# A change to a kernel

A Trainium2 kernel in raw Bass. Each change is traced through the code before it is run; then its result is given, and at the end why.

## The inputs

From the reference program:

~~~python
kernel_name = 'mk_gnn_ffn_d2_gnn_r8_99e1e2'
~~~

The reference program's inputs, by name, type and shape:

~~~text
x: float32 [1250, 512]
src: int32 [20000]
dst: int32 [20000]
L0_gnn_W: float32 [512, 1536]
L0_ffn_gate_w: float32 [512, 8]
L0_ffn_w1: float32 [8, 512, 256]
L0_ffn_w2: float32 [8, 256, 256]
L0_ffn_w3: float32 [8, 256, 512]
L0_ffn_n1: float32 [8, 256]
L0_ffn_n2: float32 [8, 256]
L1_gnn_W: float32 [512, 512]
L1_gnn_b: float32 [512]
L1_gnn_gamma: float32 [512]
L1_gnn_beta: float32 [512]
L1_ffn_w_gating: float32 [512, 6]
L1_ffn_gamma: float32 [512]
L1_ffn_w1: float32 [6, 512, 256]
L1_ffn_w2: float32 [6, 256, 512]
~~~

## The kernel

This version passes the check below. Parts that the changes do not touch are left out, as marked.

~~~python
from contextlib import ExitStack
import concourse.bass as bass
from concourse import mybir
F32 = mybir.dt.float32
BF16 = mybir.dt.bfloat16
I32 = mybir.dt.int32
U32 = mybir.dt.uint32
U16 = mybir.dt.uint16
ALU = mybir.AluOpType
ACT = mybir.ActivationFunctionType
X_AXIS = mybir.AxisListType.X
N, E = 1250, 20000
P, T = 125, 10
D, C = 512, 4
HEADS, DH = 8, 64
EP, ET = 125, 160
HALF = N // 2
SHIFT = 12
WIN = 20
GEN_WIN = 32
GROUP = 4
NEG = -1.0e30
BIG = 10000.0
TM = 128
# ... lines 25 to 28 left out
LANES = 3
LN_EPS, RMS_EPS, GATE_EPS = 1e-5, 1e-6, 1e-9
assert E == EP * ET and N == P * T and MT0 % LANES == 0 and MT1 % LANES == 0
assert WIN * EP < 2 ** SHIFT and GEN_WIN * EP < 2 ** SHIFT and ET % GEN_WIN == 0
PIECES = ((0, 512), (512, 1024), (1024, N))
TPIECES = ((0, 4), (4, 8), (8, 10))
KPIECES = ((0, 417), (417, 834), (834, N))
PAIRS = HEADS // 2
UNITS = T * PAIRS
BLOCKS = 5
ACT_BLOCKS, DVE_BLOCKS = (0, 1, 3), (2, 4)
def turned_ring():
    order = []
    for u in range(UNITS + 2):
        if u >= 2:
            order.append(("out", u - 2, 0))
        if u < UNITS:
            order += [("block", u, b) for b in range(BLOCKS)]
    return order
RING = turned_ring()
RING_AT = {entry: n for n, entry in enumerate(RING)}
def above_zero(eng, sem, value):
    if not (isinstance(value, int) and value <= 0):
        eng.wait_ge(sem, value)
def gnn_moe_kernel(nc, x, src, dst, L0_gnn_W, L0_ffn_gate_w, L0_ffn_w1, L0_ffn_w2, L0_ffn_w3,
                   L0_ffn_n1, L0_ffn_n2, L1_gnn_W, L1_gnn_b, L1_gnn_gamma, L1_gnn_beta,
                   L1_ffn_w_gating, L1_ffn_gamma, L1_ffn_w1, L1_ffn_w2, out):
    counts_d = nc.dram_tensor("counts_d", (N, N), F32).ap()
    logs_d = nc.dram_tensor("logs_d", (N, N), F32).ap()
    slots0_d = nc.dram_tensor("slots0_d", (MT0 * TM, D), F32).ap()
    slots1_d = nc.dram_tensor("slots1_d", (MT1 * TM, D), F32).ap()
    made0_d = nc.dram_tensor("made0_d", (MT0 * TM, D), F32).ap()
    made1_d = nc.dram_tensor("made1_d", (MT1 * TM, D), F32).ap()
    with ExitStack() as ctx:
        def sb(name, shape, dt=F32):
            return ctx.enter_context(nc.sbuf_tensor(name, shape, dt))
        def sem(name):
            return ctx.enter_context(nc.semaphore(name))
        X = sb("X", [P, T, D])
        XN = sb("XN", [P, T, D])
        XT = sb("XT", [128, C, N])
        R_W = sb("R_W", [128, 6144])
        R_B = sb("R_B", [128, 22500])
        R_A = sb("R_A", [128, 7680])
        Wqkv = R_W[:, :].rearrange("p (c n) -> p c n", c=C)
        QT = R_B[:, 0:5000].rearrange("p (j n) -> p j n", j=4)
        KT = R_B[:, 5000:10000].rearrange("p (j n) -> p j n", j=4)
        LNB = [R_B[0:P, 10000 + 1250 * b:10000 + 1250 * b + N] for b in range(2)]
        SC = [[R_A[0:P, 1250 * (2 * b + h):1250 * (2 * b + h) + N] for h in range(2)] for b in range(2)]
        PT = [R_W[0:P, 2 * N * b:2 * N * b + 2 * N].rearrange("p (j n) -> p j n", j=2 * T) for b in range(2)]
        OT = [R_W[:, 4 * N + P * b:4 * N + P * b + P] for b in range(2)]
# ... lines 80 to 91 left out
        CT = R_A[0:P, 1900:1900 + N]
# ... lines 93 to 105 left out
        WG = R_W[:, 4096:6144].rearrange("p (c n) -> p c n", c=C)
        def lane(off, n):
            return [R_A[:, 2560 * k + off:2560 * k + off + n] for k in range(LANES)]
        xs, xsT, act1, h1n, h2n, hT, ys = (lane(0, 512), lane(512, 512), lane(1024, 256), lane(1280, 256),
                                           lane(1536, 256), lane(1792, 256), lane(2048, 512))
        CS_A = XT[0:P, :, :]
        CS_B = XN[:, :, :].rearrange("p i d -> p (i d)")[:, 0:C * N].rearrange("p (i n) -> p i n", i=C)
        CS_C = R_B[0:P, 10000:10000 + (T - 2 * C) * N].rearrange("p (i n) -> p i n", i=T - 2 * C)
        counts_of = [part[:, i, :] for part, n in ((CS_A, C), (CS_B, C), (CS_C, T - 2 * C)) for i in range(n)]
        HS = [R_B[0:P, 12544 + D * i:12544 + D * i + D] for i in range(T)]
        BIAS, GAMMA, BETA = (R_B[:, 6144 + 512 * k:6656 + 512 * k] for k in range(3))
        AGG = [R_A[0:P, 512 * k:512 * k + 512] for k in range(2)]
        AGT = [R_A[:, 1024 + 512 * k:1536 + 512 * k].rearrange("p (c n) -> p c n", c=C) for k in range(2)]
        HG = [R_A[0:P, 2048 + 512 * k:2560 + 512 * k] for k in range(2)]
        XM = [R_W[0:P, D * i:D * i + D] for i in range(8)] + [R_A[0:P, 3072 + D * k:3072 + D * k + D] for k in range(2)]
# ... lines 121 to 125 left out
        count_rows = [R_B[0:P, 14308 + N * k:14308 + N * k + N] for k in range(5)]
        ident = sb("ident", [128, 128])
        zeros_b = sb("zeros_b", [1, 640], BF16)
        tile_off = sb("tile_off", [128, T])
# ... lines 130 to 139 left out
        neg_max = sb("neg_max", [P, 4])
# ... lines 141 to 146 left out
        before = sb("before", [128, 128])
# ... lines 148 to 168 left out
        ps = ctx.enter_context(nc.psum_tensor("ps", [128, 8 * 512], F32))
        def bank(b, rows=128, cols=512, off=0):
            return ps[0:rows, 512 * b + off:512 * b + off + cols]
# ... lines 172 to 192 left out
        def S(n):
            return s[n]
        block = ctx.enter_context(nc.Block())
# ... lines 196 to 202 left out
        def _(sp):
# ... lines 204 to 212 left out
            def store_counts(b):
                sp.wait_ge(S("ct_moved"), 3 * b + 3)
                sp.dma_start(counts_d[:, bass.ds(b * P, P)].rearrange("(i p) d -> p i d", p=P),
                             stage).then_inc(S("counts_out"), 16)
                sp.wait_ge(S("lnct_moved"), 3 * b + 3)
                sp.dma_start(logs_d[:, bass.ds(b * P, P)].rearrange("(i p) d -> p i d", p=P),
                             ln_stage).then_inc(S("logs_out"), 16)
            with sp.Fori(0, T) as b:
                store_counts(b)
            def load_logs(i):
                if i > 1:
                    sp.wait_ge(S("z_made"), 6 * PAIRS * (i - 1))
                sp.dma_start(LNB[i % 2], logs_d[i * P:i * P + P, :]).then_inc(logs_in[i % 2], 16)
# ... lines 226 to 239 left out
            for i in range(4, T):
                load_logs(i)
            sp.wait_ge(S("x_added"), T * HEADS)
            for e in range(E0):
                sp.dma_start(W1E[:, e, :].rearrange("p (c n) -> p c n", c=C),
# ... lines 245 to 252 left out
                def load(t, k, wait):
                    if wait is not None:
                        sp.wait_ge(turned, wait)
                    sp.dma_start(xs[k][:, :], slots[bass.ds(t * TM, TM), :]).then_inc(ins[k], 16)
                def store(t, k, g):
                    sp.wait_ge(moved, g * LANES + k + 1)
                    sp.dma_start(made[bass.ds(t * TM, TM), :], ys[k][:, :]).then_inc(outs[k], 16)
# ... lines 260 to 274 left out
            def load_counts():
                sp.dma_start(CS_B, counts_d[C * P:2 * C * P, :].rearrange("(i p) d -> p i d", p=P))\
                  .then_inc(S("counts_in"), 16)
# ... lines 278 to 303 left out
        def _(pe):
            pe.wait_ge(S("consts"), 1)
            pe.wait_ge(S("idx_step"), 5)
            for k in range(3):
                for r in range(2):
                    ins = pe.transpose(bank(6, EP, 80, (2 * k + r) * 80), idx_f[:, k, EP * r:EP * r + EP],
                                       ident[0:80, 0:80])
            ins.then_inc(S("idx_turned"), 1)
            pe.wait_ge(S("diag_made"), 4)
# ... lines 313 to 315 left out
            for k in range(2):
                ins = pe.matmul(bank(7, 1, T, 320 + 16 * k), spans[:, 6 + k:7 + k], ident[0:T, 0:T],
                                start=True, stop=True)
            ins.then_inc(S("ctl_sums"), 1)
            pe.wait_ge(S("ctl_ready"), 1)
            all_hold = pe.value_load(ctl[0:1, T:T + 1], min_val=0, max_val=1)
            def count_group(g0, buf, hot, free, first=False, last=False):
                for k in range(GROUP):
                    pe.wait_ge(hot, g0 + k + 1)
                    a, z = first and k == 0, last and k == GROUP - 1
                    pe.matmul(bank(2 * buf, P, 512), oh_dst[:, k, :], oh_src[:, k, 0:512], start=a, stop=z,
                              skip_group_check=True)
                    pe.matmul(bank(2 * buf + 1, P, HALF - 512), oh_dst[:, k, :], oh_src[:, k, 512:HALF],
                              start=a, stop=z, skip_group_check=True).then_inc(free, 1)
            def count_window(g0, tiles, buf, *sems):
                count_group(g0, buf, *sems, first=True)
                with pe.Fori(1, tiles // GROUP - 1) as k:
                    count_group(g0 + k * GROUP, buf, *sems)
                count_group(g0 + (tiles - GROUP), buf, *sems, last=True)
            def turn_counts(b):
                for sourced, source, turned, moved in ((S("ct_made"), CT, S("ct_turned"), S("ct_moved")),
                                                       (S("lnct_made"), lnCT, S("lnct_turned"), S("lnct_moved"))):
                    pe.wait_ge(sourced, b + 1)
                    if source is CT:
                        above_zero(pe, S("lnct_moved"), 3 * b)
                    else:
                        pe.wait_ge(S("ct_moved"), 3 * b + 3)
                    for q, (a, z) in enumerate(TPIECES):
                        for i in range(a, z):
                            ins = pe.transpose(bank(4 + q, P, P, (i - a) * P), source[:, i * P:i * P + P],
                                               ident[0:P, 0:P])
                        ins.then_inc(turned, 1)
            def fast_block(b, buf, after):
                above_zero(pe, S("packed_out"), b - 1)
                count_window(b * WIN, WIN, buf, S("hot"), S("slots_free"))
                if after is not None:
                    turn_counts(after)
# ... lines 353 to 360 left out
            with pe.Else():
                pe.nop().then_inc(S("gen_free"), GROUP)
                def general_block(b):
                    for w in range(ET // GEN_WIN):
                        above_zero(pe, S("gen_step"), b * (ET // GEN_WIN) + w)
                        count_window(b * ET + w * GEN_WIN, GEN_WIN, 0, S("gen_hot"), S("gen_free"))
                    turn_counts(b)
# ... lines 368 to 371 left out
            def route(i, n_exp):
                for c in range(C):
                    ins = pe.matmul(bank(2, P, n_exp, 8 * i), XT[:, c, i * P:i * P + P],
                                    gate_w[:, c, 0:n_exp], start=c == 0, stop=c == C - 1,
                                    skip_group_check=True)
                return ins
            def turn_rows(made0, n0, source, n_exp=0):
                for i in range(T):
                    pe.wait_ge(S("xn_made"), made0 + i + 1)
                    above_zero(pe, S("xt_moved"), n0 + i - 1 if i > 1 else n0)
                    for c in range(C):
                        ins = pe.transpose(bank(i % 2, 128, P, c * P), source[i][:, c * 128:c * 128 + 128],
                                           ident[0:P, 0:P])
                    ins.then_inc(S("xt_turned"), 1)
                    if n_exp and i:
                        pe.wait_ge(S("xt_moved"), n0 + i)
                        route(i - 1, n_exp)
# ... lines 389 to 394 left out
            for part in (1, 0):
                for j in range(4):
                    for q, (a, z) in enumerate(PIECES):
                        above_zero(pe, S("qk_moved"), n - 3)
                        for c in range(C):
                            w = part * D + j * 128
# ... lines 401 to 404 left out
            for i in range(T):
                above_zero(pe, S("v_moved"), i - 1)
                for c in range(C):
                    ins = pe.matmul(bank(i % 2, P), XT[:, c, i * P:i * P + P], Wqkv[:, c, 2 * D:3 * D],
                                    start=c == 0, stop=c == C - 1)
                ins.then_inc(S("v_turned"), 1)
            pe.wait_ge(S("v_moved"), T)
            pe.wait_ge(S("qk_moved"), 24)
            def release_ring(n):
                if n < 0:
                    return
                kind, u, b = RING[n]
                if kind == "out":
                    pe.wait_ge(S("x_added"), 2 * u + 2)
                elif b in ACT_BLOCKS:
                    pe.wait_ge(S("pt_moved_a"), 3 * u + ACT_BLOCKS.index(b) + 1)
                else:
                    pe.wait_ge(S("pt_moved_v"), 2 * u + DVE_BLOCKS.index(b) + 1)
            def scores(u):
                i, j = u // PAIRS, u % PAIRS
                for t, (a, z) in enumerate(KPIECES):
                    g = 3 * u + t
                    for h in range(2):
                        r = DH * h
                        above_zero(pe, S("z_made"), 2 * (g - 2) + h + 1 if g > 1 else 0)
                        pe.matmul(bank(2 * h + g % 2, P, z - a), QT[r:r + DH, j, i * P:i * P + P],
                                  KT[r:r + DH, j, a:z], start=True, stop=True).then_inc(S("s_made"), 1)
            def turn_weights(u):
                for b in range(BLOCKS):
                    n = RING_AT["block", u, b]
                    pe.wait_ge(S("p_made"), 2 * u + 2)
                    release_ring(n - 3)
                    for k in range(4):
                        kt, h = 2 * b + k // 2, k % 2
                        ins = pe.transpose(bank(4 + n % 3, P, P, k * P), SC[u % 2][h][:, kt * P:kt * P + P],
                                           ident[0:P, 0:P])
                    ins.then_inc(S("p_turned"), 1)
            def weigh_values(u):
                j = u % PAIRS
                above_zero(pe, S("ot_moved"), u)
                for kt in range(T):
                    if kt % 2 == 0:
                        release_ring(RING_AT["block", u, kt // 2])
                    for h in range(2):
                        r = DH * h
                        ins = pe.matmul(ps[r:r + DH, 512 * 7:512 * 7 + P],
                                        XN[:, kt, (2 * j + h) * DH:(2 * j + h) * DH + DH], PT[u % 2][:, 2 * kt + h, :],
                                        start=kt == 0, stop=kt == T - 1)
                ins.then_inc(S("o_made"), 1)
            def turn_output(u):
                n = RING_AT["out", u, 0]
                pe.wait_ge(S("ot_moved"), u + 1)
                release_ring(n - 3)
                pe.transpose(bank(4 + n % 3, P, 128), OT[u % 2], ident[:, :]).then_inc(S("ot_turned"), 1)
            scores(0)
            for u in range(UNITS + 2):
                if u + 1 < UNITS:
                    scores(u + 1)
                if u >= 2:
                    turn_output(u - 2)
                if u < UNITS:
                    turn_weights(u)
                if 1 <= u <= UNITS:
                    weigh_values(u - 1)
            pe.wait_ge(S("x_added"), T * HEADS)
            def rank(mask_sem, mask_v, m, made):
                pe.wait_ge(mask_sem, mask_v)
                pe.matmul(bank(3, P, 8 * T), before[0:P, 0:P], m, start=True, stop=True)
                pe.matmul(bank(3, 128, 8 * T, 128), ones[0:P, :], m, start=True, stop=True,
                          skip_group_check=True).then_inc(made, 1)
            pe.wait_ge(S("gate_in"), 16)
            turn_rows(T, T, normed, E0)
# ... lines 477 to 481 left out
            def turn_lane(k, bk, source, n, turned, rows_=TM):
                for c in range(n):
                    ins = pe.transpose(bank(bk, 128, rows_, c * rows_), source[:, c * 128:c * 128 + 128],
                                       ident[0:rows_, 0:rows_])
                ins.then_inc(turned, 1)
            def expert_product(k, bk, lhs, weights, e, n, width, made):
                for c in range(n):
                    ins = pe.matmul(bank(bk, TM, width), lhs[:, c * TM:c * TM + TM],
                                    weights.rearrange("p e n -> p (e n)")[:, bass.ds(e * (n * width) + c * width, width)],
                                    start=c == 0, stop=c == n - 1)
                ins.then_inc(made, 1)
# ... lines 493 to 526 left out
            def project(j):
                b = j % 2
                pe.wait_ge(S("agg_moved"), j + 1)
                above_zero(pe, S("agt_moved"), j - 1)
                for c in range(C):
                    ins = pe.transpose(bank(2 + b, 128, P, c * P), AGG[b][:, c * 128:c * 128 + 128],
                                       ident[0:P, 0:P])
                ins.then_inc(S("agg_turned"), 1)
                pe.wait_ge(S("agt_moved"), j + 1)
                above_zero(pe, S("hg_biased"), j - 1)
                for c in range(C):
                    ins = pe.matmul(bank(4 + b, P), AGT[b][:, c, 0:P], WG[:, c, :], start=c == 0, stop=c == C - 1)
                ins.then_inc(S("hg_made"), 1)
            for j in range(T):
                above_zero(pe, S("agg_moved"), j - 1)
                for i in range(T):
                    ins = pe.matmul(bank(j % 2, P), counts_of[i][:, j * P:j * P + P], HS[i],
# ... lines 544 to 575 left out
            with pe.Fori(1, MT1 // LANES) as g:
                mix1(g, True)
        @block.scalar
        def _(act):
            act.wait_ge(S("ctl_ready"), 1)
            all_hold = act.value_load(ctl[0:1, T:T + 1], min_val=0, max_val=1)
            def move_packed(b, buf):
                act.wait_ge(S("slots_free"), b * WIN + (WIN + GROUP))
                above_zero(act, S("unpacked_out"), b)
                act.activation(packed, ps[0:P, 1024 * buf:1024 * buf + HALF], ACT.Copy)\
                   .then_inc(S("packed_out"), 1)
            def counts_and_logs(b):
                act.wait_ge(S("unpacked_out"), b + 1)
                above_zero(act, S("lnct_turned"), 3 * b)
                act.activation(CT, unpacked, ACT.Copy, accum_out=deg_in[:, bass.ds(b, 1)])\
                   .then_inc(S("ct_made"), 1)
                act.wait_ge(S("max_made"), b + 1)
                act.activation(lnCT, lnCT, ACT.Ln).then_inc(S("ln_made"), 1)
                above_zero(act, S("counts_out"), b * 16)
                for q, (a, z) in enumerate(TPIECES):
                    act.wait_ge(S("ct_turned"), 3 * b + q + 1)
                    act.activation(stage[:, a:z, :],
                                   bank(4 + q, P, (z - a) * P).rearrange("p (i n) -> p i n", n=P), ACT.Copy)\
                       .then_inc(S("ct_moved"), 1)
                above_zero(act, S("logs_out"), b * 16)
                for q, (a, z) in enumerate(TPIECES):
                    act.wait_ge(S("lnct_turned"), 3 * b + q + 1)
                    act.activation(ln_stage[:, a:z, :],
# ... lines 604 to 622 left out
            def move_rows(n0):
                for i in range(T):
                    act.wait_ge(S("xt_turned"), n0 + i + 1)
                    act.activation(XT[:, :, i * P:i * P + P],
                                   bank(i % 2, 128, C * P).rearrange("p (c n) -> p c n", c=C), ACT.Copy)\
                       .then_inc(S("xt_moved"), 1)
# ... lines 629 to 631 left out
            for part in (1, 0):
                for j in range(4):
                    for q, (a, z) in enumerate(PIECES):
                        act.wait_ge(S("qk_made"), n + 1)
                        act.activation((KT if part else QT)[:, j, a:z], bank(2 + n % 4, 128, z - a), ACT.Copy,
                                       scale=1.0 if part else DH ** -0.5).then_inc(S("qk_moved"), 1)
                        n += 1
            def exponential(u, h):
                act.wait_ge(S("z_made"), 6 * u + 5 + h)
                act.activation(SC[u % 2][h], SC[u % 2][h], ACT.Exp, bias=neg_max[:, 2 * (u % 2) + h:2 * (u % 2) + h + 1],
                               scale=-1.0, accum_out=den[:, 2 * (u % 2) + h:2 * (u % 2) + h + 1])\
                   .then_inc(S("p_made"), 1)
            def move_block(u, b):
                act.wait_ge(S("p_turned"), BLOCKS * u + b + 1)
                above_zero(act, S("o_made"), u - 1)
                act.activation(PT[u % 2][:, 4 * b:4 * b + 4, :],
                               bank(4 + RING_AT["block", u, b] % 3, P, 4 * P).rearrange("p (i n) -> p i n", n=P),
                               ACT.Copy).then_inc(S("pt_moved_a"), 1)
            def move_output(u):
                act.wait_ge(S("o_made"), u + 1)
                above_zero(act, S("ot_turned"), u - 1)
                act.activation(OT[u % 2], bank(7, 128, P), ACT.Copy).then_inc(S("ot_moved"), 1)
            exponential(0, 0)
            exponential(0, 1)
            for u in range(UNITS + 1):
                if u < UNITS:
                    for b in ACT_BLOCKS:
                        move_block(u, b)
                if u + 1 < UNITS:
                    exponential(u + 1, 0)
                    exponential(u + 1, 1)
                if u >= 1:
                    move_output(u - 1)
            move_rows(T)
            act.wait_ge(S("gate_step"), 1)
            act.activation(gates[:, 0, :], gates[:, 0, :], ACT.Exp).then_inc(S("gate_exp"), 1)
            def mix0(g):
                lanes_ = range(LANES)
                for k in lanes_:
                    act.wait_ge(S("xs_turned"), g * LANES + k + 1)
                    act.activation(xsT[k], bank(2 * k), ACT.Copy).then_inc(S("xs_moved"), 1)
                for k in lanes_:
                    act.wait_ge(S("h1_made"), g * LANES + k + 1)
# ... lines 675 to 700 left out
            def mix1(g):
                lanes_ = range(LANES)
                for k in lanes_:
                    act.wait_ge(S("z_turned"), g * LANES + k + 1)
                    act.activation(xsT[k], bank(2 * k), ACT.Copy).then_inc(S("z_moved"), 1)
                for k in lanes_:
                    act.wait_ge(S("hh_made"), g * LANES + k + 1)
                    act.activation(act1[k], bank(2 * k + 1, TM, H1), ACT.Gelu).then_inc(S("gg_made"), 1)
                for k in lanes_:
                    act.wait_ge(S("gg_turned"), g * LANES + k + 1)
                    act.activation(hT[k], bank(2 * k, 128, 256), ACT.Copy).then_inc(S("gg_moved"), 1)
            with act.Fori(0, MT1 // LANES) as g:
                mix1(g)
        @block.gpsimd
        def _(pool):
            c = [0]
            def link(ins):
                c[0] += 1
                ins.then_inc(S("pool_chain"), 1)
                pool.wait_ge(S("pool_chain"), c[0])
            pool.memset(zero_rows, 0.0).then_inc(S("zero_made"), 1)
            pool.memset(ident[:, :], 0.0)
            pool.memset(ones[:, :], 1.0)
            pool.memset(half_pow[:, :], -0.5)
# ... lines 725 to 736 left out
            pool.affine_select(out=before[:, :], in_=ones[:, :], compare_op=ALU.is_gt, fill=0.0, base=0,
                               pattern=[[1, 128]], channel_multiplier=-1)
            pool.affine_select(out=ident[:, :], in_=ident[:, :], compare_op=ALU.not_equal, fill=1.0, base=0,
                               pattern=[[-1, 128]], channel_multiplier=1).then_inc(S("consts"), 1)
            def rstd_all(waited, n, eps, made):
                pool.wait_ge(waited, n)
                link(pool.tensor_scalar(rstd[0:P, :], mv[0:P, :, 1], 1.0, eps, ALU.mult, ALU.add))
                pool.tensor_tensor(rstd[0:P, :], rstd[0:P, :], half_pow[0:P, :], ALU.pow).then_inc(made, 1)
# ... lines 745 to 749 left out
            for k in range(K0):
                for i in range(T):
                    pool.indirect_dma_start(slots0_d, bass.IndirectOffsetOnAxis(ap=slot[:, k, i:i + 1], axis=0),
                                            XN[:, i, :], None).then_inc(S("rows_out"), 16)
            pool.wait_ge(S("deg_out_made"), T)
            link(pool.tensor_scalar(inv_in[:, :], deg_in[:, :], 1.0, None, ALU.max))
# ... lines 756 to 758 left out
            def inverse_rms(n, step, made, k):
                pool.wait_ge(step, n)
                pool.tensor_tensor(rms[:, k:k + 1], ssum[:, k:k + 1], half_pow[:, 0:1], ALU.pow).then_inc(made, 1)
# ... lines 762 to 769 left out
            def rstd_tile(waited, n, i, scale, made):
                r = rstd[0:P, i:i + 1]
                pool.wait_ge(waited, n)
                link(pool.tensor_scalar(r, mv[0:P, i, 1:2], 1.0, LN_EPS, ALU.mult, ALU.add))
                if scale is None:
                    pool.tensor_tensor(r, r, half_pow[0:P, 0:1], ALU.pow).then_inc(made, 1)
                else:
                    link(pool.tensor_tensor(r, r, half_pow[0:P, 0:1], ALU.pow))
                    pool.tensor_tensor(r, r, scale, ALU.mult).then_inc(made, 1)
# ... lines 779 to 786 left out
            def next_norms(j):
                rstd_tile(S("ln_stat"), 3 * T + 2 * j + 1, j, None, S("ln_rstd"))
                rstd_tile(S("ln_stat"), 3 * T + 2 * j + 2, j, None, S("ln_rstd"))
# ... lines 790 to 797 left out
            for i in range(T):
                pool.indirect_dma_start(slots1_d, bass.IndirectOffsetOnAxis(ap=slot[:, 0, i:i + 1], axis=0),
                                        XN[:, i, :], None).then_inc(S("rows1_out"), 16)
            for k in range(LANES):
                pool.wait_ge(yy_out[k], 16 * (MT1 // LANES))
# ... lines 803 to 808 left out
        def _(dve):
            c = [0]
            def link(ins):
                c[0] += 1
                ins.then_inc(S("dve_chain"), 1)
                dve.wait_ge(S("dve_chain"), c[0])
# ... lines 815 to 837 left out
            def step(ins, n):
                ins.then_inc(S("span_step"), 1)
                dve.wait_ge(S("span_step"), n)
# ... lines 841 to 855 left out
            def row_stats(source, i):
                link(dve.bn_stats(stats[0:P, i, :], source[:, i, :]))
                dve.bn_aggr(mv[0:P, i, :], stats[0:P, i, :]).then_inc(S("ln_stat"), 1)
            def layer_norm_stats(source):
                for i in range(T):
                    row_stats(source, i)
            def layer_norm_rows(n, source, scale=None):
                dve.wait_ge(S("ln_rstd"), n)
                for i in range(T):
                    if scale is None:
                        dve.tensor_scalar(XN[:, i, :], source[:, i, :], mv[0:P, i, 0:1], rstd[0:P, i:i + 1],
                                          ALU.subtract, ALU.mult).then_inc(S("xn_made"), 1)
                    else:
                        link(dve.tensor_scalar(XN[:, i, :], source[:, i, :], mv[0:P, i, 0:1], rstd[0:P, i:i + 1],
                                               ALU.subtract, ALU.mult))
                        scale(i)
# ... lines 872 to 876 left out
            def unpack(b, source_sem, source_n):
                dve.wait_ge(source_sem, source_n)
                above_zero(dve, S("ct_made"), b)
                dve.tensor_scalar(unpacked[:, 0:HALF], packed, 2 ** SHIFT - 1, None, ALU.bitwise_and)
                dve.tensor_scalar(unpacked[:, HALF:N], packed, SHIFT, None, ALU.logical_shift_right)\
                   .then_inc(S("unpacked_out"), 1)
            def floor_one(b):
                dve.wait_ge(S("ct_made"), b + 1)
                dve.tensor_scalar(lnCT, CT, 1.0, None, ALU.max).then_inc(S("max_made"), 1)
                dve.tensor_scalar(penalty, CT, 0.5, NEG, ALU.is_lt, ALU.mult).then_inc(S("pen_made"), 1)
            def log_counts(b):
                dve.wait_ge(S("ln_made"), b + 1)
                dve.wait_ge(S("pen_made"), b + 1)
                dve.tensor_tensor(lnCT, lnCT, penalty, ALU.add).then_inc(S("lnct_made"), 1)
            def hot_group(g0, w0, hot, free):
                for k in range(GROUP):
                    dve.wait_ge(free, g0 + k + 1)
                    dve.tensor_scalar(oh_dst[:, k, :], iota_dst, win[:, 0, w0 + k:w0 + k + 1], None, ALU.is_equal)
                    dve.tensor_scalar(oh_src[:, k, :], iota_src, win[:, 1, w0 + k:w0 + k + 1],
                                      win[:, 2, w0 + k:w0 + k + 1], ALU.is_equal, ALU.mult).then_inc(hot, 1)
            def make_window(b, start, tiles, made, n):
                off = tile_off[0:EP, bass.ds(b, 1)] if not isinstance(b, int) else tile_off[0:EP, b:b + 1]
                dve.tensor_scalar(win[:, 0, 0:tiles], idxT[:, 0, bass.ds(start, tiles)], off, None, ALU.subtract)
                dve.tensor_copy(win[:, 1:3, 0:tiles], idxT[:, 1:3, bass.ds(start, tiles)]).then_inc(made, 1)
                dve.wait_ge(made, n)
            def fast_block(b, after):
                start = dve.value_load(ctl[0:1, bass.ds(b, 1)], min_val=0, max_val=ET - WIN)
                above_zero(dve, S("hot"), b * WIN)
                make_window(b, start, WIN, S("win_made"), b + 1)
                for w0 in range(0, WIN, GROUP):
                    hot_group(b * WIN + w0, w0, S("hot"), S("slots_free"))
                    if after is not None and w0 == 0:
                        unpack(after, S("packed_out"), after + 1)
                    if after is not None and w0 == 8:
                        floor_one(after)
                    if after is not None and w0 == 16:
                        log_counts(after)
# ... lines 914 to 921 left out
            with dve.Else():
                NW = ET // GEN_WIN
# ... lines 924 to 932 left out
                        def gstep(ins, n):
                            ins.then_inc(S("gen_fold"), 1)
                            dve.wait_ge(S("gen_fold"), gs + n)
# ... lines 936 to 951 left out
            for i in range(T):
                dve.wait_ge(S("v_turned"), i + 1)
                if i == 0:
                    dve.wait_ge(S("xt_turned"), T)
                dve.tensor_copy(XN[:, i, :], bank(i % 2, P)).then_inc(S("v_moved"), 1)
            dve.wait_ge(S("lnct_moved"), 3 * T)
            def negate_scores(u, t):
                i, j = u // PAIRS, u % PAIRS
                a, z = KPIECES[t]
                g = 3 * u + t
                if t == 0:
                    if j == 0:
                        dve.wait_ge(logs_in[i % 2], 16 * (i // 2) + 16)
                    above_zero(dve, S("p_turned"), BLOCKS * (u - 1))
                for h in range(2):
                    dve.wait_ge(S("s_made"), 2 * g + h + 1)
                    least = neg_max[:, 2 * (u % 2) + h:2 * (u % 2) + h + 1]
                    if t:
                        dve.wait_ge(S("z_made"), 2 * (g - 1) + h + 1)
                    dve.tensor_tensor_reduce(SC[u % 2][h][:, a:z], bank(2 * h + g % 2, P, z - a), LNB[i % 2][:, a:z],
                                             -1.0, least if t else 3.0e38, ALU.add, ALU.min, least)\
                       .then_inc(S("z_made"), 1)
            def move_block(u, b):
                dve.wait_ge(S("p_turned"), BLOCKS * u + b + 1)
                above_zero(dve, S("o_made"), u - 1)
                dve.tensor_copy(PT[u % 2][:, 4 * b:4 * b + 4, :],
                                bank(4 + RING_AT["block", u, b] % 3, P, 4 * P).rearrange("p (i n) -> p i n", n=P))\
                   .then_inc(S("pt_moved_v"), 1)
            def inverse_den(u):
                two = slice(2 * (u % 2), 2 * (u % 2) + 2)
                dve.wait_ge(S("p_made"), 2 * u + 2)
                above_zero(dve, S("x_added"), 2 * (u - 1))
                dve.reciprocal(rden[:, two], den[:, two]).then_inc(S("rden_made"), 1)
                dve.wait_ge(S("rden_made"), 2 * u + 1)
                dve.scalar_tensor_tensor(rden[:, two], neg_max[:, two], -0.1 * NEG, rden[:, two],
                                         ALU.is_lt, ALU.mult).then_inc(S("rden_made"), 1)
            def add_output(u):
                i, j = u // PAIRS, u % PAIRS
                n = RING_AT["out", u, 0]
                dve.wait_ge(S("ot_turned"), u + 1)
                dve.wait_ge(S("rden_made"), 2 * u + 2)
                for h in range(2):
                    xa = X[:, i, (2 * j + h) * DH:(2 * j + h) * DH + DH]
                    dve.scalar_tensor_tensor(xa, bank(4 + n % 3, P, DH, h * DH),
                                             rden[:, 2 * (u % 2) + h:2 * (u % 2) + h + 1], xa,
                                             ALU.mult, ALU.add).then_inc(S("x_added"), 1)
            def out_degree(i):
                dve.wait_ge(count_rows_in[i % 5], 16 * (i // 5) + 16)
                dve.tensor_reduce(deg_out[:, i:i + 1], count_rows[i % 5], X_AXIS, ALU.add)\
                   .then_inc(S("deg_out_made"), 1)
            dve.wait_ge(S("counts_out"), 16 * T)
            for t in range(3):
                negate_scores(0, t)
            for u in range(UNITS + 2):
                if u + 1 < UNITS:
                    negate_scores(u + 1, 0)
                if u >= 2:
                    add_output(u - 2)
                if u < UNITS:
                    inverse_den(u)
                if u + 1 < UNITS:
                    negate_scores(u + 1, 1)
                if u < UNITS:
                    move_block(u, DVE_BLOCKS[0])
                if u + 1 < UNITS:
                    negate_scores(u + 1, 2)
                if u < UNITS:
                    move_block(u, DVE_BLOCKS[1])
                if u < T:
                    out_degree(u)
                elif u % PAIRS == 2 and u >= T + PAIRS:
                    for i in (range(u // PAIRS) if u == T + PAIRS else (u // PAIRS - 1,)):
                        dve.wait_ge(S("x_added"), (i + 1) * HEADS)
                        row_stats(X, i)
            dve.wait_ge(S("x_added"), T * HEADS)
            def two_best():
                for i in range(T):
                    ins = dve.max(top[:, i, :], logits[:, i, :])
                link(ins)
                for i in range(T):
                    ins = dve.max_index(top_i[:, i, :], top[:, i, :], logits[:, i, :])
                link(ins)
# ... lines 1034 to 1051 left out
            def slots_of(masks, tiles, experts, made):
# ... lines 1053 to 1066 left out
                link(dve.tensor_tensor(place[0:P, :, :], place[0:P, :, :],
                                       cnt[0:P, 3:4, :].to_broadcast([P, T, 8]), ALU.add))
                for k, m in enumerate(masks):
                    link(dve.tensor_tensor(logits[:, :, :], m, place[0:P, :, :], ALU.mult))
                    link(dve.tensor_reduce(slot_f[:, k, :], logits[:, :, :], X_AXIS, ALU.add))
# ... lines 1072 to 1081 left out
            def mix0(g):
# ... lines 1083 to 1113 left out
                for k in lanes_:
                    n = g * LANES + k + 1
                    dve.wait_ge(S("y_made"), n)
                    above_zero(dve, y_out[k], g * 16)
                    dve.tensor_copy(ys[k], bank(2 * k + 1)).then_inc(S("y_moved"), 1)
            mix0(0)
            with dve.Fori(1, MT0 // LANES) as g:
                mix0(g)
            def add_rows(i, n, gate, nth):
                dve.scalar_tensor_tensor(X[:, i, :], rows[n], gate, X[:, i, :],
                                         ALU.mult, ALU.add).then_inc(S("rows_added"), 1)
                dve.wait_ge(S("rows_added"), nth)
            def rows_over_root(i):
                dve.wait_ge(S("ln_rstd"), 2 + i + 1)
                dve.tensor_scalar(HS[i], X[:, i, :], mv[0:P, i, 0:1], rstd[0:P, i:i + 1],
                                  ALU.subtract, ALU.mult).then_inc(S("hs_made"), 1)
# ... lines 1130 to 1139 left out
            def finish(j):
                b = j % 2
                dve.wait_ge(S("hg_made"), j + 1)
                dve.tensor_tensor(HG[b], bank(4 + b, P), BIAS[0:P, :], ALU.add).then_inc(S("hg_biased"), 1)
                dve.wait_ge(S("hg_biased"), j + 1)
                link(dve.bn_stats(stats[0:P, j, :], HG[b]))
                dve.bn_aggr(mv[0:P, j, :], stats[0:P, j, :]).then_inc(S("hg_stat"), 1)
                dve.wait_ge(S("hg_stat"), j + 1)
                dve.wait_ge(S("hg_rstd"), j + 1)
                link(dve.tensor_scalar(HG[b], HG[b], mv[0:P, j, 0:1], rstd[0:P, j:j + 1], ALU.subtract, ALU.mult))
                link(dve.tensor_tensor(HG[b], HG[b], GAMMA[0:P, :], ALU.mult))
                dve.tensor_tensor(HG[b], HG[b], BETA[0:P, :], ALU.add).then_inc(S("hg_shift"), 1)
            def add_layer(j):
                dve.wait_ge(S("hg_gelu"), j + 1)
                link(dve.tensor_tensor(X[:, j, :], X[:, j, :], HG[j % 2], ALU.add))
                row_stats(X, j)
                dve.wait_ge(S("ln_rstd"), 2 + T + 2 * j + 1)
                dve.tensor_scalar(XM[j], X[:, j, :], mv[0:P, j, 0:1], rstd[0:P, j:j + 1],
                                  ALU.subtract, ALU.mult).then_inc(S("xn_made"), 1)
                dve.wait_ge(S("xn_made"), 2 * T + j + 1)
                link(dve.bn_stats(stats[0:P, j, :], XM[j]))
                dve.bn_aggr(mv[0:P, j, :], stats[0:P, j, :]).then_inc(S("ln_stat"), 1)
# ... lines 1162 to 1177 left out
            for i in range(T):
                link(dve.tensor_scalar(XN[:, i, :], XM[i], mv[0:P, i, 0:1], rstd[0:P, i:i + 1],
                                       ALU.subtract, ALU.mult))
                dve.tensor_tensor(XN[:, i, :], XN[:, i, :], GAM1[0:P, :], ALU.mult).then_inc(S("xn_made"), 1)
            dve.wait_ge(S("log1_made"), 1)
            link(dve.memset(logits[:, :, :], -3.0e38))
# ... lines 1184 to 1208 left out
            def mix1(g):
                for k in range(LANES):
                    dve.wait_ge(S("yy_made"), g * LANES + k + 1)
                    above_zero(dve, yy_out[k], g * 16)
                    dve.tensor_copy(ys[k], bank(2 * k + 1)).then_inc(S("yy_moved"), 1)
# ... lines 1214 to 1220 left out
_INS = ["x", "src", "dst", "L0_gnn_W", "L0_ffn_gate_w", "L0_ffn_w1", "L0_ffn_w2", "L0_ffn_w3", "L0_ffn_n1",
        "L0_ffn_n2", "L1_gnn_W", "L1_gnn_b", "L1_gnn_gamma", "L1_gnn_beta", "L1_ffn_w_gating", "L1_ffn_gamma",
        "L1_ffn_w1", "L1_ffn_w2"]
_OUTS = [((N, D), "float32")]
def kernel(**inputs):
# ... lines 1226 to 1231 left out
    for name in _INS:
        a = _np.ascontiguousarray(inputs[name])
        arrays[f"in_{name}_dram"] = a
        args.append(nc.dram_tensor(f"in_{name}_dram", a.shape, _mybir.dt.from_np(a.dtype), kind="ExternalInput").ap())
    for i, (shape, dtype) in enumerate(_OUTS):
        dt = _mybir.dt.from_np(_np.dtype(dtype))
        args.append(nc.dram_tensor(f"out_{i}_dram", shape, dt, kind="ExternalOutput").ap())
# ... lines 1239 to 1242 left out
~~~

## The check

Each version is built for the chip and then run in the instruction-level simulator with its race detector on. The run must end, and the outputs must be finite and agree with the reference within bounds. A version can fail by a data race, a semaphore race, a deadlock, NaN or inf, wrong values, a read of memory that it has not written, or a refusal by the build. The simulator fills memory that was never written with NaN and refuses most reads of bytes that still belong to an earlier tile.

## Change 1, to the kernel above

~~~diff
--- before.py
+++ after.py
@@ -420,9 +420,10 @@
                     pe.wait_ge(S("pt_moved_a"), 3 * u + ACT_BLOCKS.index(b) + 1)
                 else:
                     pe.wait_ge(S("pt_moved_v"), 2 * u + DVE_BLOCKS.index(b) + 1)
-            def scores(u):
+            def scores(u, thirds):
                 i, j = u // PAIRS, u % PAIRS
-                for t, (a, z) in enumerate(KPIECES):
+                for t in thirds:
+                    a, z = KPIECES[t]
                     g = 3 * u + t
                     for h in range(2):
                         r = DH * h
@@ -432,23 +433,23 @@
             def turn_weights(u):
                 for b in range(BLOCKS):
                     n = RING_AT["block", u, b]
-                    pe.wait_ge(S("p_made"), 2 * u + 2)
                     release_ring(n - 3)
                     for k in range(4):
-                        kt, h = 2 * b + k // 2, k % 2
+                        h, kt = (4 * b + k) // T, (4 * b + k) % T
+                        pe.wait_ge(S("p_made"), 2 * u + h + 1)
                         ins = pe.transpose(bank(4 + n % 3, P, P, k * P), SC[u % 2][h][:, kt * P:kt * P + P],
                                            ident[0:P, 0:P])
                     ins.then_inc(S("p_turned"), 1)
             def weigh_values(u):
                 j = u % PAIRS
                 above_zero(pe, S("ot_moved"), u)
+                for b in range(BLOCKS):
+                    release_ring(RING_AT["block", u, b])
                 for kt in range(T):
-                    if kt % 2 == 0:
-                        release_ring(RING_AT["block", u, kt // 2])
                     for h in range(2):
                         r = DH * h
                         ins = pe.matmul(ps[r:r + DH, 512 * 7:512 * 7 + P],
-                                        XN[:, kt, (2 * j + h) * DH:(2 * j + h) * DH + DH], PT[u % 2][:, 2 * kt + h, :],
+                                        XN[:, kt, (2 * j + h) * DH:(2 * j + h) * DH + DH], PT[u % 2][:, T * h + kt, :],
                                         start=kt == 0, stop=kt == T - 1)
                 ins.then_inc(S("o_made"), 1)
             def turn_output(u):
@@ -456,14 +457,16 @@
                 pe.wait_ge(S("ot_moved"), u + 1)
                 release_ring(n - 3)
                 pe.transpose(bank(4 + n % 3, P, 128), OT[u % 2], ident[:, :]).then_inc(S("ot_turned"), 1)
-            scores(0)
+            scores(0, (0, 1, 2))
             for u in range(UNITS + 2):
                 if u + 1 < UNITS:
-                    scores(u + 1)
+                    scores(u + 1, (0, 1))
                 if u >= 2:
                     turn_output(u - 2)
                 if u < UNITS:
                     turn_weights(u)
+                if u + 1 < UNITS:
+                    scores(u + 1, (2,))
                 if 1 <= u <= UNITS:
                     weigh_values(u - 1)
             pe.wait_ge(S("x_added"), T * HEADS)
@@ -659,9 +662,10 @@
                         move_block(u, b)
                 if u + 1 < UNITS:
                     exponential(u + 1, 0)
-                    exponential(u + 1, 1)
                 if u >= 1:
                     move_output(u - 1)
+                if u + 1 < UNITS:
+                    exponential(u + 1, 1)
             move_rows(T)
             act.wait_ge(S("gate_step"), 1)
             act.activation(gates[:, 0, :], gates[:, 0, :], ACT.Exp).then_inc(S("gate_exp"), 1)
@@ -1005,14 +1009,13 @@
             for u in range(UNITS + 2):
                 if u + 1 < UNITS:
                     negate_scores(u + 1, 0)
+                    negate_scores(u + 1, 1)
+                if u < UNITS:
+                    move_block(u, DVE_BLOCKS[0])
                 if u >= 2:
                     add_output(u - 2)
                 if u < UNITS:
                     inverse_den(u)
-                if u + 1 < UNITS:
-                    negate_scores(u + 1, 1)
-                if u < UNITS:
-                    move_block(u, DVE_BLOCKS[0])
                 if u + 1 < UNITS:
                     negate_scores(u + 1, 2)
                 if u < UNITS:
~~~

### Trace

1. The hunks, in order.
   - PE `scores(u, thirds)`: selects key pieces; touches banks `2*h + g%2` (0 to 3), `z_made`, `s_made`.
   - PE `turn_weights`: the `p_made` wait becomes `2*u + h + 1` per transpose; block contents change to `h, kt = (4*b+k)//T, (4*b+k)%T`; ring banks 4 to 6, `p_turned`.
   - PE `weigh_values`: all five ring releases come first; PT is read at `T*h + kt`; bank 7.
   - PE main loop: third 2 of `scores(u+1)` moves behind `turn_weights(u)`.
   - ACT loop: `exponential(u+1, 1)` moves behind `move_output(u-1)`.
   - DVE loop: `negate_scores(u+1, 1)` and `move_block(u, 2)` move ahead of `add_output(u-2)` and `inverse_den(u)`.

2. `scores`: does a bank get overwritten before it is read? The wait is `2*(g-2)+h+1`. For u=1, t=0, g=3: `z_made` >= 3 for h=0, which is the reduction of g=1, and g=1 used the same bank, 2h+1. For t=2, g=5: the wait is 7 for h=0, the reduction of g=3. `s_made` still increments in g, h order, since the (0,1) call precedes the (2,) call. The DVE waits `2*g+h+1` match. Closed by the unchanged g arithmetic.

3. `turn_weights` layout. Block b holds linear indices 4b to 4b+3. b=0: h=0, kt 0..3. b=2: indices 8, 9 are h=0, kt 8, 9; indices 10, 11 are h=1, kt 0, 1. b=4: indices 16..19 are h=1, kt 6..9. Both movers write `PT[u%2][:, 4*b:4*b+4, :]`, so PT index n holds h=n//10, kt=n%10. The read `T*h + kt` fits; the maximum is 19 of 20 rows.

4. Are the exponentials ready when read? ACT issues `exponential(u,0)` and then `exponential(u,1)`, so `p_made` reaches 2u+1 and then 2u+2. Blocks 0 and 1 need only h=0. From b=2, k=2 the wait is 2u+2. All increments come from ACT's strict FIFO, so the value identifies the head.

5. `weigh_values(u-1)`: releases for blocks 0 to 4 wait on `pt_moved_a` up to 3(u-1)+3 and `pt_moved_v` up to 2(u-1)+2, covering all PT rows. PT reuse: a mover of u waits `o_made` >= u-1, which is met by `weigh_values(u-2)`, the last reader of that parity.

6. SC, `neg_max` and `den` reuse. `negate_scores(u+1,0)` waits `p_turned` >= 5u, so every transpose of u-1 is complete before its SC buffer is rewritten. The old `neg_max` is used by `inverse_den(u-1)`, which sits in the preceding DVE iteration, and the exp reads are covered by that function's `p_made` wait. `den` for u+1 is written after `z_made` >= 6(u+1)+5, which comes from `negate_scores(u+1,2)`, behind `inverse_den(u)` and the earlier `inverse_den(u-1)`.

7. ACT order: can `move_output(u-1)` ahead of `exponential(u+1,1)` starve the PE? It needs `o_made` >= u, from `weigh_values(u-1)` in PE iteration u. That follows `turn_weights(u)`, which needs `p_made` <= 2u+2, and `exponential(u,1)` belongs to ACT iteration u-1. It also follows `scores(u+1,(2,))`, which needs `negate_scores(u+1,0)`. Neither needs `exponential(u+1,1)`. This edge by itself forms no cycle.

8. DVE order: does `move_block(u,2)` ahead of `add_output(u-2)` close a cycle through the ring? `turned_ring` gives u=0: n 0..4; u=1: n 5..9; u=2: `out 0` at n=10, blocks (2,0)..(2,4) at n 11..15. Each ring entry waits for entry n-3.

9. Iteration 0. PE: block (0,3) releases n=0 and (0,4) releases n=1, both moved by ACT. DVE: `negate_scores(1,0)` and `(1,1)` have their scores; `move_block(0,2)` waits `p_turned` >= 3, which needs no ring release; `add_output` is absent. `inverse_den(0)` needs `p_made` 2, present. `negate_scores(1,2)` receives its scores after `turn_weights(0)`, and `move_block(0,4)` follows. Progress.

10. Iteration 1. PE blocks (1,0), (1,1), (1,2) at n=5, 6, 7 release (0,2), (0,3), (0,4), all moved in iteration 0. (1,3) and (1,4) release (1,0) and (1,1), moved by ACT. DVE `move_block(1,2)` waits `p_turned` >= 8, reached. `move_block(1,4)` then gives `pt_moved_v` = 4. ACT moves output 0, so `ot_moved` = 1.

11. Iteration 2 on the PE. `scores(3,(0,1))` has its banks free. `turn_output(0)`, n=10, releases n=7, block (1,2): `pt_moved_v` >= 3, met. In `turn_weights(2)`, b=0 (n=11) releases n=8 and b=1 (n=12) releases n=9, `pt_moved_v` >= 4, met; `p_turned` becomes 12. b=2 is n=13 and releases n=10, whose kind is `out`: `pe.wait_ge(S("x_added"), 2 * u + 2)` with u=0 needs `x_added` >= 2.

12. Iteration 2 on the DVE. After `negate_scores(3,0)` and `(3,1)`, `move_block(2, DVE_BLOCKS[0])` executes `dve.wait_ge(S("p_turned"), BLOCKS * u + b + 1)` = 13. The only printed increments of `x_added` are in `add_output`, and `add_output(0)` is now the next call behind this wait. The total also fits that single source: 40 units times 2 gives 80, which equals the final wait T*HEADS = 80. So the PE holds at `x_added` >= 2 with `p_turned` at 12, and the DVE holds at `p_turned` >= 13 with `x_added` at 0.

13. Could another queue free either side? ACT increments neither semaphore; its `move_block(2,3)` waits `p_turned` >= 14 and stalls as well. The cycle involves no timing: both waits stand in program order on their own queues, and the Trainium skill names an unsatisfiable set of semaphore waits as a usual cause of kernel hangs.

14. Weighing. The relayout of PT, the split scores, the per-head `p_made` wait and the ACT reorder all close. Nothing found in iterations 0 and 1 fails earlier. The partly omitted `counts_and_logs`, mix and slot code is untouched and takes no part in the cycle. The forecast is a deadlock in iteration u=2: PE block (2,2) needs the bank of output 0 released, while the DVE wants block (2,2) before it reads output 0. It holds on every schedule.

Verdict before the run: it deadlocks (chance of passing: 2 in 100).

### Result

The version failed with a data race.

~~~text
RaceCondition: Single-core race (core 0)
WRITE(neg_max) without proper synchronization with prior op READ(neg_max) which is DVE instruction #557, but this WRITE is only synchronized with DVE instructions through #556.
Prior Instruction I-9454 : DVE TensorScalarPtr wait:S[rden_made]>=1 out=[dt.float32@rden_set:[[4, 125], [1, 2]]] in=[dt.float32@neg_max_set:[[4, 125], [1, 2]], 100000000000000010000000000000, dt.float32@rden_set:[[4, 125], [1, 2]]] op0=AluOpType.is_lt reverse0=False op1=AluOpType.mult reverse1=False apply_transpose=False is_tensor_scalar_addr=False is_scalar_tensor_tensor=True is_tensor_tensor_scan=False negate_second_output=False  update:S[rden_made]++1
Current Instruction I-9467 : DVE TENSOR_TENSOR_REDUCE_ADD_MIN wait:S[s_made]>=13 out=[dt.float32@R_A_set:[[7680, 125], [1, 417]], dt.float32@neg_max_set:[[4, 125], [1, 1]]] in=[dt.float32@ps_set:[[4096, 125], [1, 417]], dt.float32@R_B_set+10000:[[22500, 125], [1, 417]], 300000000000000000000000000000000000000, -1] isa_opcode=174 verify=True op_name=TENSOR_TENSOR_REDUCE_ADD_MIN rd1_en=True subdim=0 shape=CustomDveShape.TTSS imm2=0.0 row=1 perf_max=0 stateful=False 
~~~

## Trying a fix

The message pairs `inverse_den(0)` (its `rden_made` wait is 1) with `negate_scores(2, 0)`, h=0, whose `s_made` wait is 2*6+0+1 = 13. Instruction #557 reads `neg_max` columns 0 and 1; the reduction rewrites column 0. Formerly `negate_scores(1, 1)` stood behind `inverse_den(0)`, and the `z_made` wait of `negate_scores(1, 2)` covered #557. The DVE hunk moved it ahead, so waits reach only #556, the reciprocal. Step 6 took queue order for completion. A wait on the count of `inverse_den(u-2)` is needed: `rden_made` >= 2*(u-1), placed where every such overwrite starts. Behind it stands the deadlock of steps 11 and 12: `add_output` must precede `move_block(u, DVE_BLOCKS[0])`, since block (u, 2) reuses its bank. `negate_scores(u + 1, 1)` may stay early.

~~~diff
--- before.py
+++ after.py
@@ -968,4 +968,5 @@
                         dve.wait_ge(logs_in[i % 2], 16 * (i // 2) + 16)
                     above_zero(dve, S("p_turned"), BLOCKS * (u - 1))
+                    above_zero(dve, S("rden_made"), 2 * (u - 1))
                 for h in range(2):
                     dve.wait_ge(S("s_made"), 2 * g + h + 1)
@@ -1011,8 +1012,8 @@
                     negate_scores(u + 1, 0)
                     negate_scores(u + 1, 1)
+                if u >= 2:
+                    add_output(u - 2)
                 if u < UNITS:
                     move_block(u, DVE_BLOCKS[0])
-                if u >= 2:
-                    add_output(u - 2)
                 if u < UNITS:
                     inverse_den(u)
~~~

For unit 2 the new wait is `rden_made` >= 2, the increment of #557; it was issued an iteration earlier, so it cannot block. `add_output(0)` now needs only `turn_output(0)`, which precedes `turn_weights(2)`, and releases entry 10 before entry 13 is awaited. The two banks' counts, `den` and `rden` reuse and the final `x_added` total still fit. The remaining risk is a race resting on left-out lines that the old order covered by accident; it seems small. Chance of passing: 90 in 100.

The patched version passed the check.

The pass confirms both edits together; neither was run alone, and the patched version was not run on a chip. The patch cures the race by a counted wait. It gives up part of the change: `move_block(u, DVE_BLOCKS[0])` again follows `add_output(u - 2)`. One word of the forecast is false: "needs only `turn_output(0)`". `add_output(0)` also waits for `rden_made` >= 2, which the new wait has already seen.

## Why change 1 failed

The rule that order on VectorE is no proof that an earlier compute instruction's read is complete is the checker's, shown by the message. Before the change a `z_made` wait on an instruction behind the read protected the column.

On a chip harm is unlikely: the Trainium skill makes VectorE strict FIFO, and four DVE instructions stand between the two. It reports that one intervening operation removes stale read-after-write. Write-after-read is not measured there, and the chip was not run.

The deadlock has its own rule, by the code: a queue must not wait for a ring entry before it has freed the bank that the entry reuses.

The trace in hindsight. Step 6 went wrong. It closed `neg_max` with "`inverse_den(u-1)`, which sits in the preceding DVE iteration". The `2 * u + 2` wait on `rden_made` is in `add_output(u)`, two iterations later, too late for this overwrite. Listing which `z_made` values come from instructions behind `inverse_den(0)`, before and after the move, would have shown the lost cover.

Step 14's "Nothing found in iterations 0 and 1 fails earlier" is therefore false: the race lies in DVE iteration 1, ahead of iteration 2.

The cycle of steps 11 to 13 holds by the code. It is a second fault that no run showed, since the race stopped the check first, and the patched version removes both at once.

To carry over. When calls on one engine are reordered, list for each reused buffer the wait that proved its last reader complete, including waits on increments of later instructions, and recheck which instruction now makes each increment. A deadlock found later in the loop does not excuse closing an earlier reuse on program order.
